# A change to a kernel

A Trainium2 kernel in Tile for eight cores. Each change is traced through the code before it is run; then its result is given, and at the end why.

## The inputs

From the reference program:

~~~python
kernel_name = 'mk_conv_seq_d1_conv_nchw256_40551f'
~~~

The reference program's inputs, by name, type and shape, before any split over the cores:

~~~text
x: bfloat16 [16, 256, 96, 96]
L0_conv_prototypes: bfloat16 [1, 16, 256]
L0_conv_pos_embed: bfloat16 [1, 256, 64, 64]
L0_conv_q_w: bfloat16 [256, 256]
L0_conv_q_b: bfloat16 [256]
L0_conv_k_w: bfloat16 [256, 256]
L0_conv_k_b: bfloat16 [256]
L0_conv_v_w: bfloat16 [256, 256]
L0_conv_v_b: bfloat16 [256]
L0_conv_out_w: bfloat16 [256, 256]
L0_conv_out_b: bfloat16 [256]
L0_conv_dw_w: bfloat16 [256, 1, 3, 3]
L0_conv_bn_g: bfloat16 [256]
L0_conv_bn_b: bfloat16 [256]
L0_conv_bn_mean: bfloat16 [256]
L0_conv_bn_var: bfloat16 [256]
L0_conv_gn_g: bfloat16 [256]
L0_conv_gn_b: bfloat16 [256]
~~~

## The kernel

This version passes the check below.

~~~python
import numpy as np
import ml_dtypes
import concourse.bass as bass
from concourse import mybir
from concourse.expressions_rust import smax, smin
from concourse.libnrt import PhysicalAddress
from concourse.replica_groups import get_dma_mask_from_physical, logical_to_physical_core_id
BF = mybir.dt.bfloat16
F32 = mybir.dt.float32
ACT = mybir.ActivationFunctionType
ALU = mybir.AluOpType
AX = mybir.AxisListType
ET = mybir.EngineType
NCORES = 8
B, C, H, W, P = 16, 256, 96, 96, 16
HW = H * W
AB = [1, 2, 3, 4, 5, 6, 7, 8, 0]
NA = len(AB)
SR = H // NCORES
SP_ = SR * W
NSL = 4
UQ = HW // 2
DEPTH = 3
NWARM = 10
EPS = 1e-5
SCALE = C ** -0.5
def input_shard_spec():
    return {}
def _consts():
    ident = np.eye(128, dtype=np.float32)
    s0 = np.zeros((128, 98), np.float32)
    s1 = np.zeros((128, 98), np.float32)
    for w in range(96):
        s0[w, w + 1] = 1
        s1[w, w] = 1
    u6 = np.zeros((128, 96), np.float32)
    for w in range(96):
        k, r = divmod(w, 3)
        for j, v in {0: ((2 * k - 1, 1), (2 * k, 5)), 1: ((2 * k, 3), (2 * k + 1, 3)),
                     2: ((2 * k + 1, 5), (2 * k + 2, 1))}[r]:
            u6[min(max(j, 0), 63), w] += v
    e = np.zeros((128, 2, 256), np.float32)
    mo = np.zeros((128, 2), np.float32)
    for j in range(2):
        for r in range(4):
            dy = r - j
            for p in range(P):
                if 0 <= dy <= 2:
                    e[dy * 3 + 0, j, r * 16 + p] = 1
                    e[dy * 3 + 1, j, 64 + r * 16 + p] = 1
                    e[dy * 3 + 2, j, 128 + r * 16 + p] = 1
                if dy == 1:
                    mo[64 + r * 16 + p, j] = 1
    cb = np.concatenate([ident, s0, s1, u6, e.reshape(128, 512)], axis=1).astype(ml_dtypes.bfloat16)
    blk = np.kron(np.eye(4, dtype=np.float32), np.ones((32, 32), np.float32)) / (32.0 * HW)
    cf = np.concatenate([blk, mo], axis=1).astype(np.float32)
    m = np.ones((8, 14), np.float32)
    m[0, 0] = 0
    m[7, 13] = 0
    return cb, cf, m
def kernel(tc, ins, outs):
    nc = tc.nc
    out = outs[0]
    x = ins["x"]
    I = {k[len("L0_conv_"):]: v for k, v in ins.items() if k.startswith("L0_conv_")}
    cbn, cfn, mn = _consts()
    cb_d = nc.inline_tensor(cbn, name="cst_b")
    cf_d = nc.inline_tensor(cfn, name="cst_f")
    m_d = nc.inline_tensor(mn, name="cst_m")
    from contextlib import ExitStack
    with ExitStack() as es:
        sb = es.enter_context(tc.sbuf_pool(name="sb", bufs=1))
        wk = es.enter_context(tc.sbuf_pool(name="wk", bufs=2))
        pcv = es.enter_context(tc.psum_pool(name="pcv", bufs=2))
        py = es.enter_context(tc.psum_pool(name="py", bufs=1))
        pm = es.enter_context(tc.psum_pool(name="pm", bufs=2))
        pid = nc.sync.partition_id()
        pida = nc.scalar.partition_id()
        slots = [sb.tile([128, HW], BF, name=f"slot{k}") for k in range(NSL)]
        xB = sb.tile([128, 2, HW], BF, name="xB")
        xA = [sb.tile([128, 2, 14, W], BF, name=f"xA{b}") for b in range(NA)]
        stx = [sb.tile([128, 16], F32, name=f"stx{b}") for b in range(NA)]
        rst = [sb.tile([128, 8, 16], F32, name=f"rst{b}") for b in range(NA)]
        PLA = sb.tile([96, 15, 16], BF, name="PLA")
        PLB = sb.tile([96, 8, SR * 16], BF, name="PLB")
        cb = sb.tile([128, cbn.shape[1]], BF, name="cb")
        cf = sb.tile([128, cfn.shape[1]], F32, name="cf")
        mA = sb.tile([96, 14], F32, name="mA")
        prot = sb.tile([16, C], BF, name="prot")
        imB = sb.tile([128, 48, 98], BF, name="imB")
        scratch, off = imB[:].rearrange("p a b -> p (a b)"), [0]
        def carve(*shape):
            n = int(np.prod(shape))
            v = scratch[:, off[0]:off[0] + n]
            off[0] += n + n % 2
            if len(shape) == 2:
                return v.rearrange("p (a b) -> p a b", b=shape[1])
            return v.rearrange("p (a b c) -> p a b c", b=shape[1], c=shape[2])
        kw, qw, vw, ow = carve(2, C), carve(2, C), carve(2, C), carve(2, C)
        posA = carve(2, 10, 64)
        Msb, owT = carve(2, C), carve(2, C)
        dwr = sb.tile([128, 2, 9], BF, name="dwr")
        obr = sb.tile([1, C], BF, name="obr")
        names = ["k_b", "q_b", "v_b", "bn_g", "bn_b", "bn_mean", "bn_var", "gn_g", "gn_b"]
        vc = sb.tile([128, len(names), 2], BF, name="vc")
        ident, S0, S1, U6 = cb[:, 0:128], cb[0:96, 128:226], cb[0:96, 226:324], cb[0:64, 324:420]
        E = [cb[0:9, 420 + 256 * j:676 + 256 * j] for j in range(2)]
        blk, mo = cf[:, 0:128], [cf[:, 128 + j:129 + j] for j in range(2)]
        xr = x.rearrange("b (h p) r w -> b p h r w", p=128)
        xrow = x.rearrange("b c r w -> (b c r) w")
        posr = I["pos_embed"].rearrange("o (h p) i j -> (o p) h i j", p=128)
        w2 = lambda n: I[n].rearrange("(h p) e -> p h e", p=128)
        v2 = lambda n: I[n].rearrange("(h p) -> p h", p=128)
        def load_strip(b):
            if AB[b]:
                src = xrow[bass.ds(pid * SR + (AB[b] * C * H - 1), C * H), :].rearrange("(h p r) w -> p h r w", p=128, r=H)
                nc.sync.dma_start(out=xA[b][:], in_=src[:, :, 0:14, :])
            else:
                top = smax(pid * SR - 1, 0)
                bot = smin(pid * SR + SR, H - 1)
                nc.sync.dma_start(out=xA[b][:, :, 1:13, :], in_=xr[0][:, :, bass.ds(pid * SR, SR), :])
                nc.sync.dma_start(out=xA[b][:, :, 0:1, :], in_=xr[0][:, :, bass.ds(top, 1), :])
                nc.sync.dma_start(out=xA[b][:, :, 13:14, :], in_=xr[0][:, :, bass.ds(bot, 1), :])
        nc.sync.dma_start(out=kw, in_=w2("k_w"))
        nc.scalar.dma_start(out=qw, in_=w2("q_w"))
        nc.sync.dma_start(out=prot[:], in_=I["prototypes"][0])
        nc.scalar.dma_start(out=cb[:], in_=cb_d[:, :])
        nc.sync.dma_start(out=posA[:, :, 1:9, :], in_=posr[:, :, bass.ds(pid * 8, 8), :])
        nc.scalar.dma_start(out=posA[:, :, 0:1, :], in_=posr[:, :, bass.ds(smax(pida * 8 - 1, 0), 1), :])
        nc.scalar.dma_start(out=posA[:, :, 9:10, :], in_=posr[:, :, bass.ds(smin(pida * 8 + 8, 63), 1), :])
        load_strip(0)
        nc.sync.dma_start(out=mA[:], in_=m_d[bass.ds(pid, 1), :].broadcast_to([96, 14]))
        nc.scalar.dma_start(out=ow, in_=w2("out_w"))
        nc.scalar.dma_start(out=vw, in_=w2("v_w"))
        with nc.allow_non_contiguous_dma("vectors"):
            for i, n in enumerate(names):
                nc.gpsimd.dma_start(out=vc[:, i, :], in_=v2(n))
                if i == 2:
                    nc.gpsimd.dma_start(out=obr[:], in_=I["out_b"].rearrange("(o c) -> o c", o=1))
                    nc.gpsimd.dma_start(out=dwr[:], in_=I["dw_w"].rearrange("(h p) o a b -> p h (o a b)", p=128))
        nc.sync.dma_start(out=cf[:], in_=cf_d[:, :])
        for b in range(1, NA):
            load_strip(b)
        mhalf = sb.tile([128, 2], F32, name="mhalf")
        nc.vector.memset(mhalf[:], -0.5)
        nc.gpsimd.memset(xB[:, 0, :].bitcast(F32), 0.0)
        ENG = {ET.PE, ET.DVE, ET.Activation, ET.Pool}
        es.enter_context(tc.manual_schedule(engines=ENG))
        ones = sb.tile([1, 128], BF, name="ones")
        nc.vector.memset(ones[:], 1.0)
        for b in range(NA):
            nc.vector.memset(stx[b][:], 0.0)
        kb_bc = sb.tile([128, 2, 16], BF, name="kb_bc")
        vb_bc = sb.tile([128, 2, 128], BF, name="vb_bc")
        protT = sb.tile([128, 2, 16], BF, name="protT")
        t = pm.tile([128, 2, 16], BF, name="pm")
        for h in range(2):
            nc.tensor.transpose(t[:, h, :], prot[:, h * 128:(h + 1) * 128], ident[0:16, 0:16])
        nc.vector.tensor_copy(out=protT[:], in_=t[:])
        nc.vector.tensor_copy(out=kb_bc[:], in_=vc[:, 0, :].unsqueeze(2).broadcast_to([128, 2, 16]))
        tM = [pm.tile([128, C], F32, name="pm") for h in range(2)]
        for h in range(2):
            for d in range(2):
                nc.tensor.matmul(tM[h][:], lhsT=kw[:, d, h * 128:(h + 1) * 128], rhs=qw[:, d, :], start=d == 0, stop=d == 1)
        nc.vector.tensor_copy(out=Msb[:, 0, :], in_=tM[0][:])
        nc.scalar.copy(out=Msb[:, 1, :], in_=tM[1][:])
        AT = sb.tile([128, 2, 16], BF, name="AT")
        Mq = sb.tile([128, 2], BF, name="Mq")
        a0 = sb.tile([1, 16], BF, name="a0")
        ta = pm.tile([128, 2, 16], F32, name="pm")
        for h in range(2):
            cs = slice(h * 128, (h + 1) * 128)
            for d in range(2):
                nc.tensor.matmul(ta[:, h, :], lhsT=qw[:, d, cs], rhs=kb_bc[:, d, :], start=d == 0, stop=False)
            for d in range(2):
                nc.tensor.matmul(ta[:, h, :], lhsT=Msb[:, d, cs], rhs=protT[:, d, :], start=False, stop=d == 1)
        nc.vector.tensor_scalar(out=AT[:], in0=ta[:], scalar1=SCALE, scalar2=None, op0=ALU.mult)
        tq = pm.tile([128, 2], F32, name="pm")
        for h in range(2):
            for d in range(2):
                nc.tensor.matmul(tq[:, h:h + 1], lhsT=kw[:, d, h * 128:(h + 1) * 128], rhs=vc[:, 1, d:d + 1], start=d == 0, stop=d == 1)
        nc.scalar.copy(out=Mq[:], in_=tq[:])
        ta = pm.tile([1, 16], F32, name="pm")
        for d in range(2):
            nc.tensor.matmul(ta[:], lhsT=vc[:, 1, d:d + 1], rhs=kb_bc[:, d, :], start=d == 0, stop=False)
        for d in range(2):
            nc.tensor.matmul(ta[:], lhsT=Mq[:, d:d + 1], rhs=protT[:, d, :], start=False, stop=d == 1)
        nc.vector.tensor_scalar(out=a0[:], in0=ta[:], scalar1=SCALE, scalar2=None, op0=ALU.mult)
        t = pm.tile([64, 10, 16], F32, name="pm")
        for i in range(10):
            for h in range(2):
                nc.tensor.matmul(t[:, i, :], lhsT=posA[:, h, i, :], rhs=AT[:, h, :], start=not (i or h), stop=False)
        nc.tensor.matmul(t[:], lhsT=ones[:, 0:64], rhs=a0[:].unsqueeze(1).broadcast_to([1, 10, 16]), start=False, stop=True)
        GA = sb.tile([64, 160], BF, name="GA")
        nc.vector.tensor_copy(out=GA[:], in_=t[:].rearrange("p i q -> p (i q)"))
        def logits(bs):
            lg = pm.tile([96, 14 * len(bs), 16], F32, name="pm")
            for k, b in enumerate(bs):
                for r in range(14):
                    for h in range(2):
                        nc.tensor.matmul(lg[:, 14 * k + r, :], lhsT=xA[b][:, h, r, :], rhs=AT[:, h, :],
                                         start=not (k or r or h), stop=False)
            return lg
        def add_position(lg, n):
            for k in range(n):
                nc.tensor.matmul(lg[:, 14 * k:14 * k + 14, :].rearrange("p r q -> p (r q)"), lhsT=ident[0:96, 0:96],
                                 rhs=PLA[:, 0:14, :].rearrange("p r q -> p (r q)"), start=False, stop=k == n - 1)
        lg0 = logits([0])
        t = pm.tile([96, 160], F32, name="pm")
        nc.tensor.matmul(t[:], lhsT=U6, rhs=GA[:], start=True, stop=True)
        t6 = sb.tile([96, 5, 2, 16], F32, name="t6")
        nc.vector.tensor_scalar(out=t6[:].rearrange("p a b q -> p (a b q)"), in0=t[:], scalar1=1.0 / 36, scalar2=None, op0=ALU.mult)
        t3 = sb.tile([96, 4, 16], F32, name="t3")
        plv = PLA[:].rearrange("p (k r) q -> p k r q", r=3)
        nc.vector.tensor_scalar(out=t3[:], in0=t6[:, 1:5, 0, :], scalar1=3.0, scalar2=None, op0=ALU.mult)
        nc.vector.scalar_tensor_tensor(out=plv[:, :, 0, :], in0=t6[:, :, 0, :], scalar=5.0, in1=t6[:, :, 1, :], op0=ALU.mult, op1=ALU.add)
        nc.vector.scalar_tensor_tensor(out=plv[:, :, 1, :], in0=t6[:, :, 1, :], scalar=5.0, in1=t6[:, :, 0, :], op0=ALU.mult, op1=ALU.add)
        nc.vector.scalar_tensor_tensor(out=plv[:, 0:4, 2, :], in0=t6[:, 0:4, 1, :], scalar=3.0, in1=t3[:], op0=ALU.mult, op1=ALU.add)
        add_position(lg0, 1)
        def soft1(lg, n, k=0):
            L = wk.tile([96, 28, 16], F32, name="L")
            s = wk.tile([96, 28], F32, name="s")
            nc.vector.tensor_reduce(out=s[:, 0:n], in_=lg[:, 0:n], axis=AX.X, op=ALU.max)
            nc.vector.tensor_tensor(out=L[:, 0:n], in0=lg[:, 0:n], in1=s[:, 0:n].unsqueeze(2).broadcast_to([96, n, 16]), op=ALU.subtract)
            nc.scalar.activation(out=L[:, 0:n], in_=L[:, 0:n], func=ACT.Exp)
            return L
        def soft2(L, n, attn_out, mask=None):
            r_ = wk.tile([96, 28], F32, name="rr")
            nc.vector.tensor_reduce(out=r_[:, 0:n], in_=L[:, 0:n], axis=AX.X, op=ALU.add)
            nc.vector.reciprocal(out=r_[:, 0:n], in_=r_[:, 0:n])
            if mask is not None:
                for k in range(0, n, 14):
                    nc.vector.tensor_tensor(out=r_[:, k:k + 14], in0=r_[:, k:k + 14], in1=mask, op=ALU.mult)
            nc.vector.tensor_tensor(out=attn_out, in0=L[:, 0:n], in1=r_[:, 0:n].unsqueeze(2).broadcast_to([96, n, 16]), op=ALU.mult)
        vf = sb.tile([128, len(names), 2], F32, name="vf")
        inv = sb.tile([128, 2], F32, name="inv")
        beta = sb.tile([128, 2], F32, name="beta")
        dws = sb.tile([128, 2, 9], BF, name="dws")
        dwT = sb.tile([9, C], BF, name="dwT")
        protR = sb.tile([128, 2, 8, 16], BF, name="protR")
        M2 = sb.tile([128, 2, C], BF, name="M2")
        nc.vector.tensor_copy(out=vb_bc[:], in_=vc[:, 2, :].unsqueeze(2).broadcast_to([128, 2, 128]))
        nc.vector.tensor_copy(out=protR[:], in_=protT[:].unsqueeze(2).broadcast_to([128, 2, 8, 16]))
        for d in range(2):
            t = pm.tile([128, 2, 128], BF, name="pm")
            for c in range(2):
                nc.tensor.transpose(t[:, c, :], ow[:, c, d * 128:(d + 1) * 128], ident)
            nc.scalar.copy(out=owT[:, d, :], in_=t[:].rearrange("p c q -> p (c q)"))
        L0 = soft1(lg0, 14)
        for h in range(2):
            t = pm.tile([128, C], F32, name="pm")
            for d in range(2):
                nc.tensor.matmul(t[:], lhsT=vw[:, d, h * 128:(h + 1) * 128], rhs=owT[:, d, :], start=d == 0, stop=d == 1)
            nc.scalar.copy(out=M2[:, h, :], in_=t[:])
        nc.vector.tensor_copy(out=vf[:], in_=vc[:])
        nc.gpsimd.tensor_scalar(out=inv[:], in0=vf[:, 6, :], scalar1=EPS, scalar2=None, op0=ALU.add)
        nc.gpsimd.tensor_tensor(out=inv[:], in0=inv[:], in1=mhalf[:], op=ALU.pow)
        att0 = wk.tile([96, 28, 16], BF, name="attnA")
        soft2(L0, 14, att0[:, 0:14], mask=mA[:])
        nc.vector.tensor_tensor(out=inv[:], in0=inv[:], in1=vf[:, 3, :], op=ALU.mult)
        nc.vector.tensor_tensor(out=dws[:], in0=dwr[:], in1=inv[:].unsqueeze(2).broadcast_to([128, 2, 9]), op=ALU.mult)
        tv_ = pm.tile([128, C], F32, name="pm")
        for d in range(2):
            nc.tensor.matmul(tv_[:], lhsT=protR[:, d].rearrange("p a q -> p (a q)"), rhs=M2[:, d, :], start=d == 0, stop=False)
        for d in range(2):
            nc.tensor.matmul(tv_[:], lhsT=vb_bc[:, d, :], rhs=owT[:, d, :], start=False, stop=False)
        nc.tensor.matmul(tv_[:], lhsT=ones[:], rhs=obr[:], start=False, stop=True)
        VR = sb.tile([128, C], F32, name="VR")
        nc.scalar.copy(out=VR[:], in_=tv_[:])
        t = pm.tile([9, 2, 128], BF, name="pm")
        for h in range(2):
            nc.tensor.transpose(t[:, h, :], dws[:, h, :], ident)
        nc.vector.tensor_copy(out=dwT[:], in_=t[:].rearrange("p h q -> p (h q)"))
        W1, W2, WO = [], [], []
        tw = []
        for j in range(2):
            t = pcv.tile([128, 2, 512], F32, name="cv")
            nc.tensor.matmul(t[:, 0, 0:C], lhsT=E[j][:, 0:128], rhs=dwT[:], start=True, stop=True)
            nc.tensor.matmul(t[:, 1, 0:C], lhsT=E[j][:, 128:256], rhs=dwT[:], start=True, stop=True)
            tw.append(t)
        warm = py.tile([128, 2, 512], F32, name="yp")
        for k in range(NWARM):
            nc.tensor.matmul(warm[:, k % 2, :], lhsT=ident, rhs=xA[0][:, 0, 0:6, :].rearrange("p r w -> p (r w)")[:, 0:512],
                             start=True, stop=True)
        for j in range(2):
            w12 = sb.tile([128, 2, C], BF, name=f"w12_{j}")
            wo = sb.tile([128, C], BF, name=f"wo_{j}")
            nc.vector.tensor_tensor(out=w12[:], in0=tw[j][:, :, 0:C], in1=VR[:].unsqueeze(1).broadcast_to([128, 2, C]), op=ALU.mult)
            nc.scalar.activation(out=wo[:], in_=VR[:], func=ACT.Copy, scale=mo[j])
            W1.append(w12[:, 0, :])
            W2.append(w12[:, 1, :])
            WO.append(wo)
        nc.vector.tensor_tensor(out=beta[:], in0=inv[:], in1=vf[:, 5, :], op=ALU.mult)
        nc.vector.tensor_tensor(out=beta[:], in0=vf[:, 4, :], in1=beta[:], op=ALU.subtract)
        nc.gpsimd.memset(xB[:, 1, :].bitcast(F32), 0.0)
        bsrc = xr.rearrange("b p h r w -> b p h (r w)")[bass.ds(pid + (NA - 1), 1)]
        for q in range(4):
            cs = slice(q * 24 * W, (q + 1) * 24 * W)
            nc.sync.dma_start(out=xB[:, :, cs], in_=bsrc[:, :, :, cs].rearrange("o p h f -> (o p) h f"), cond=pid > 0)
        def softmax(rows, pl, attn_out):
            n = len(rows)
            lg = pm.tile([96, n, 16], F32, name="pm")
            for r in range(n):
                for h in range(2):
                    nc.tensor.matmul(lg[:, r, :], lhsT=rows[r][h], rhs=AT[:, h, :], start=not (r or h), stop=False)
            nc.tensor.matmul(lg[:].rearrange("p r q -> p (r q)"), lhsT=ident[0:96, 0:96], rhs=pl.rearrange("p r q -> p (r q)"),
                             start=False, stop=True)
            soft2(soft1(lg, n), n, attn_out)
        def im2col(attn, im, g0, ng):
            t = pm.tile([128, ng, 98], F32, name="pm")
            for g in range(ng):
                a = attn[:, 2 * (g0 + g):2 * (g0 + g) + 4, :].rearrange("p r q -> p (r q)")
                nc.tensor.matmul(t[0:64, g, :], lhsT=a, rhs=S0, start=True, stop=True)
                nc.tensor.matmul(t[64:128, g, :], lhsT=a, rhs=S1, start=True, stop=True)
            nc.scalar.copy(out=im[:, g0:g0 + ng, :], in_=t[:])
        def conv_pe(im, h, xv, g0, ng):
            hs = slice(h * 128, (h + 1) * 128)
            n = ng * W
            cv = pcv.tile([128, 2, 512], F32, name="cv")
            yp = py.tile([128, 2, 512], F32, name="yp")
            i0, i2 = im[:, g0:g0 + ng, 0:96], im[:, g0:g0 + ng, 2:98]
            for j in range(2):
                nc.tensor.matmul(cv[:, j, 0:n], lhsT=W1[j][:, hs], rhs=i0, start=True, stop=False)
                nc.tensor.matmul(cv[:, j, 0:n], lhsT=W2[j][:, hs], rhs=i2, start=False, stop=True)
            for j in range(2):
                nc.tensor.matmul(yp[:, j, 0:n], lhsT=ident, rhs=xv[:, g0:g0 + ng, j, :], start=True, stop=False)
                nc.tensor.matmul(yp[:, j, 0:n], lhsT=WO[j][:, hs], rhs=i0, start=False, stop=True)
            return cv, yp, h, xv, g0, ng
        def conv_post(c, acc, hook=lambda: None):
            cv, yp, h, xv, g0, ng = c
            n = ng * W
            g = wk.tile([128, 2, 384], BF, name="g")
            nc.scalar.activation(out=g[:, :, 0:n], in_=cv[:, :, 0:n], func=ACT.Gelu, bias=beta[:, h:h + 1])
            for j in range(2):
                nc.vector.scalar_tensor_tensor(
                    out=xv[:, g0:g0 + ng, j, :], in0=yp[:, j, 0:n].rearrange("p (g w) -> p g w", w=W), scalar=1.0,
                    in1=g[:, j, 0:n].rearrange("p (g w) -> p g w", w=W), op0=ALU.mult, op1=ALU.add, accum_out=acc[:, j:j + 1])
                hook()
        def affine(mean, msq, gamma, shift, sc, pool_pow):
            I32 = mybir.dt.int32
            m, v, a, b_ = (sc[:, k] for k in range(4))
            tt, ts, stt = nc.vector.tensor_tensor, nc.vector.tensor_scalar, nc.vector.scalar_tensor_tensor
            nc.vector.tensor_copy(out=m, in_=mean)
            yield
            tt(out=v, in0=m, in1=m, op=ALU.mult)
            yield
            stt(out=v, in0=msq, scalar=EPS, in1=v, op0=ALU.add, op1=ALU.subtract)
            yield
            if pool_pow:
                nc.gpsimd.tensor_scalar(out=v, in0=v, scalar1=EPS, scalar2=None, op0=ALU.max)
                nc.gpsimd.tensor_tensor(out=a, in0=v, in1=mhalf[:], op=ALU.pow)
            else:
                ts(out=v, in0=v, scalar1=EPS, scalar2=None, op0=ALU.max)
                yield
                ts(out=a.bitcast(I32), in0=v.bitcast(I32), scalar1=1, scalar2=None, op0=ALU.arith_shift_right)
                yield
                ts(out=a.bitcast(I32), in0=a.bitcast(I32), scalar1=-1.0, scalar2=float(0x5F3759DF), op0=ALU.mult, op1=ALU.add)
                yield
                for _ in range(3):
                    tt(out=b_, in0=a, in1=a, op=ALU.mult)
                    yield
                    stt(out=b_, in0=b_, scalar=-0.5, in1=v, op0=ALU.mult, op1=ALU.mult)
                    yield
                    stt(out=a, in0=b_, scalar=1.5, in1=a, op0=ALU.add, op1=ALU.mult)
                    yield
            tt(out=a, in0=a, in1=gamma, op=ALU.mult)
            yield
            tt(out=b_, in0=m, in1=a, op=ALU.mult)
            yield
            tt(out=b_, in0=shift, in1=b_, op=ALU.subtract)
            yield
        junk = sb.tile([128, SP_], BF, name="junk")
        yA = [xA[b][:, :, 1:13, :].rearrange("p h r w -> p h (r w)") for b in range(NA)]
        NU = 2 * NA
        NSUB = 2 * NSL
        grp = [list(range(8))]
        nsem = 1 + NA + 4 + NSL + NU + 2 * NSUB
        with tc.collective(replica_groups=grp, shared_outs=[PLB[:], *(r[:] for r in rst), *(s[:] for s in slots)], sems=nsem) as cc:
            it = iter(cc.sems)
            take = lambda n: [next(it) for _ in range(n)]
            s_pl, = take(1)
            s_st, s_first, s_land, s_open = take(NA), take(4), take(NSL), take(NU)
            s_sub, s_credit = take(NSUB), take(NSUB)
            inc = cc.remote_dma_broadcast_einops(PLB[:], PLA[:, 1:13, :].rearrange("p r q -> p (r q)"), remote_sem=s_pl,
                                                 repeat="R p f -> S p R f")
            cc.wait_inc(s_pl, inc, acquire=[PLB[:]])
            outr = out.rearrange("b (h p) r w -> b h p (r w)", p=128)
            def route(arm, to):
                src = arm.pa.phys % 128
                dst = logical_to_physical_core_id(arm.logical - arm.logical % 8 + to, arm.node_id_4)
                pa = PhysicalAddress.from_phys(dst, node_id=arm.node_id_4)
                m = get_dma_mask_from_physical(src, dst)
                assert m.bit_count() == (16 if (to or arm.logical) % 8 < 4 else 8), (arm, to)
                return dict(pid=pa.pnc, routing_id=pa.rid), m
            def columns(at):
                im = wk.tile([128, 6, 98], BF, name="imA")
                im2col(at, im, 0, 3)
                im2col(at, im, 3, 3)
                return im
            def finish(bs):
                nb = len(bs)
                tot = wk.tile([128, 8], F32, name="tot")
                for i, b in enumerate(bs):
                    nc.vector.tensor_reduce(out=tot[:, 4 * i:4 * i + 4], in_=rst[b][:].rearrange("p r (k q) -> p k r q", q=4),
                                            axis=AX.XY, op=ALU.add)
                    yield
                t = pm.tile([128, 4 * nb], F32, name="pm")
                nc.tensor.matmul(t[:], lhsT=blk, rhs=tot[:, 0:4 * nb], start=True, stop=True)
                yield
                tv = t[:].rearrange("p (b h k) -> p b h k", h=2, k=2)
                sct = wk.tile([128, 4, 4], F32, name="sc")
                sc = sct[:, :, 0:2 * nb].rearrange("p k (b h) -> p k b h", h=2)
                bc = lambda v: v.unsqueeze(1).broadcast_to([128, nb, 2])
                yield from affine(tv[:, :, :, 0], tv[:, :, :, 1], bc(vf[:, 7, :]), bc(vf[:, 8, :]), sc, bs == [0])
                for i, b in enumerate(bs):
                    for h in range(2):
                        nc.vector.tensor_scalar(out=yA[b][:, h, :], in0=yA[b][:, h, :], scalar1=sct[:, 2, 2 * i + h:2 * i + h + 1],
                                                scalar2=sct[:, 3, 2 * i + h:2 * i + h + 1], op0=ALU.mult, op1=ALU.add)
                        yield
            def stats_send(b):
                inc = cc.remote_dma_broadcast_einops(rst[b][:], stx[b][:], remote_sem=s_st[b], repeat="R p f -> S p R f")
                cc.wait_inc(s_st[b], inc, acquire=[rst[b][:]])
            strips = lambda u: slots[u % NSL][:, SP_:8 * SP_]
            def open_slot(b):
                for u in (2 * b, 2 * b + 1):
                    if u >= NSL:
                        inc = cc.remote_sem_update_broadcast(s_open[u], release=[strips(u)]).ins.remote_sem_inc()
                        cc.wait_inc(s_open[u], inc, block_collective=True)
            def incs(r):
                return 16 if r < 4 else 8
            arrivals = sum(incs(r) for r in range(1, 8))
            def arm_strip(arm, b, stores):
                rank = arm.logical % 8
                npc = 2 if b == 0 else 1
                n = SP_ // npc
                if rank:
                    to, m = route(arm, 0)
                for h in range(2):
                    u = 2 * b + h
                    land = slots[u % NSL][:, SP_:8 * SP_].rearrange("p (r f) -> p r f", r=7)
                    if rank:
                        for k in range(npc):
                            cc.remote_dma(land[:, rank - 1, k * n:(k + 1) * n], yA[b][:, h, k * n:(k + 1) * n],
                                          remote_sem=s_first[2 * h + k] if b == 0 else s_land[u % NSL], dma_engine_mask=m, **to)
                    else:
                        o = outr[AB[b], h]
                        store(stores, o[:, 0:SP_], yA[b][:, h, :])
                        for k in range(npc):
                            src = land[:, :, k * n:(k + 1) * n]
                            cc.wait_inc(s_first[2 * h + k] if b == 0 else s_land[u % NSL], arrivals, acquire=[src])
                            store(stores, o[:, SP_:].rearrange("p (r f) -> p r f", r=7)[:, :, k * n:(k + 1) * n], src)
            def store(stores, dst, src):
                ins = nc.sync.dma_start(out=dst, in_=src)
                if len(stores) >= DEPTH:
                    tc.add_manual_dep(ins.ins, stores[-DEPTH].ins.name,
                                      mybir.DependencyInfo(mybir.DependencyClass.Sync, mybir.DependencyReason.DATA),
                                      reason="few stores queued, so that a slot's release is not behind them")
                stores.append(ins)
            units = [(h, s, q) for h in range(2) for s in (1, 4, 2, 6, 3, 5, 7) for q in range(2)]
            def arm_units(arm, stores):
                rank = arm.logical % 8
                if rank:
                    to, m = route(arm, 0)
                for v, (h, s, q) in enumerate(units):
                    k = v % NSUB
                    land = slots[k // 2][:, (k % 2) * UQ:(k % 2 + 1) * UQ]
                    if rank == s:
                        cc.wait_inc(s_credit[k], 1, block_collective=True)
                        cc.remote_dma(land, xB[:, h, q * UQ:(q + 1) * UQ], remote_sem=s_sub[k], dma_engine_mask=m, **to)
                    elif not rank:
                        to, m = route(arm, s)
                        cc.remote_sem_update(s_credit[k], dma_engine_mask=m & -m, release=[land], **to)
                        cc.wait_inc(s_sub[k], incs(s), acquire=[land])
                        store(stores, outr[s + (NA - 1), h][:, q * UQ:(q + 1) * UQ], land)
            def send_strip(b):
                open_slot(b)
                for arm in tc.SwitchCoreId([ET.Pool, ET.SP]):
                    arm_strip(arm, b, [])
            ims = {0: columns(att0)}
            ats = {}
            running = []
            def hook(n=1):
                for _ in range(n):
                    if running and next(running[0], running) is running:
                        running.pop(0)
            def drain():
                while running:
                    hook()
            blks = [(h, q) for h in range(2) for q in range(2)]
            groups = {1: [2, 3], 3: [4, 5], 5: [6, 7], 7: [8]}
            lg1 = None
            for b in range(NA):
                xv = [xA[b][:, h, 1:13, :].rearrange("p (g j) w -> p g j w", j=2) for h in range(2)]
                st = stx[b][:].rearrange("p (h k q) -> p h k q", h=2, k=2)
                def square(k):
                    h, q = blks[k]
                    nc.scalar.activation(out=junk[:, 0:SP_ // 2], in_=yA[b][:, h, q * (SP_ // 2):(q + 1) * (SP_ // 2)], func=ACT.Square,
                                         accum_out=st[:, h, 1, q:q + 1])
                c = conv_pe(ims[b], 0, xv[0], 0, 3)
                for k in range(4):
                    nxt = conv_pe(ims[b], blks[k + 1][0], xv[blks[k + 1][0]], 3 * blks[k + 1][1], 3) if k < 3 else None
                    h, q = blks[k]
                    conv_post(c, st[:, h, 0, 2 * q:2 * q + 2], hook)
                    c = nxt
                    if k:
                        square(k - 1)
                    if b == 0 and k == 0:
                        lg1 = logits([1])
                        add_position(lg1, 1)
                    if b == 0 and k == 3:
                        square(3)
                        stats_send(0)
                        L1 = soft1(lg1, 14)
                        at1 = wk.tile([96, 28, 16], BF, name="attnA")
                        soft2(L1, 14, at1[:, 0:14], mask=mA[:])
                        ats[1] = at1[:, 0:14]
                        ims[1] = columns(ats[1])
                    if b == 1 and k == 1:
                        running.append(finish([0]))
                        drain()
                        send_strip(0)
                    if b in groups and k == 1:
                        bs = groups[b]
                        n = 14 * len(bs)
                        lg = logits(bs)
                        add_position(lg, len(bs))
                        Lg = soft1(lg, n)
                    if b in groups and k == 2:
                        at = wk.tile([96, 28, 16], BF, name="attnA")
                        soft2(Lg, n, at[:, 0:n], mask=mA[:])
                        ats.update({m: at[:, 14 * i:14 * i + 14] for i, m in enumerate(bs)})
                if b:
                    if b + 1 < NA:
                        ims[b + 1] = columns(ats[b + 1])
                    square(3)
                    stats_send(b)
                if b == 2:
                    running.append(finish([1]))
                    drain()
                    send_strip(1)
                if b in (3, 5, 7):
                    running.append(finish([b - 1, b]))
                if b == 4:
                    drain()
                    send_strip(2)
                    send_strip(3)
                if b == 6:
                    drain()
                    send_strip(4)
            running.append(finish([NA - 1]))
            drain()
            at = sb.tile([96, 98, 16], BF, name="attnB")
            nc.vector.memset(at[:, 0:1, :], 0.0)
            nc.vector.memset(at[:, 97:98, :], 0.0)
            pl = PLB[:].rearrange("p a (r q) -> p (a r) q", q=16)
            for q in range(4):
                rows = [[xB[:, h, r * W:(r + 1) * W] for h in range(2)] for r in range(24 * q, 24 * q + 24)]
                softmax(rows, pl[:, 24 * q:24 * q + 24, :], at[:, 1 + 24 * q:25 + 24 * q, :])
            for g in range(12):
                im2col(at, imB, 4 * g, 4)
            for h in range(2):
                sums = wk.tile([128, 24], F32, name="sums")
                sq = wk.tile([128, 12], F32, name="sq")
                st2 = wk.tile([128, 2], F32, name="st2")
                xv = xB[:, h, :].rearrange("p (g j w) -> p g j w", j=2, w=W)
                c = conv_pe(imB, h, xv, 0, 4)
                for g in range(12):
                    conv_post(c, sums[:, 2 * g:2 * g + 2])
                    if g < 11:
                        c = conv_pe(imB, h, xv, 4 * g + 4, 4)
                    nc.scalar.activation(out=junk[:, 0:8 * W], in_=xB[:, h, g * 8 * W:(g + 1) * 8 * W], func=ACT.Square,
                                         accum_out=sq[:, g:g + 1])
                nc.vector.tensor_reduce(out=st2[:, 0:1], in_=sums[:], axis=AX.X, op=ALU.add)
                nc.vector.tensor_reduce(out=st2[:, 1:2], in_=sq[:], axis=AX.X, op=ALU.add)
                t = pm.tile([128, 2], F32, name="pm")
                nc.tensor.matmul(t[:], lhsT=blk, rhs=st2[:], start=True, stop=True)
                sc = wk.tile([128, 4, 1], F32, name="scB")
                for _ in affine(t[:, 0:1], t[:, 1:2], vf[:, 7, h:h + 1], vf[:, 8, h:h + 1], sc, False):
                    pass
                for q in range(2):
                    cs = slice(q * UQ, (q + 1) * UQ)
                    nc.vector.tensor_scalar(out=xB[:, h, cs], in0=xB[:, h, cs], scalar1=sc[:, 2, 0:1], scalar2=sc[:, 3, 0:1],
                                            op0=ALU.mult, op1=ALU.add)
            for b in range(5, NA):
                send_strip(b)
            for arm in tc.SwitchCoreId([ET.Pool, ET.SP]):
                arm_units(arm, [])
~~~

## The check

Each version is built for the chip and then run in the instruction-level simulator with its race detector on. The run must end, and the outputs must be finite and agree with the reference within bounds. A version can fail by a data race, a semaphore race, a deadlock, NaN or inf, wrong values, a read of memory that it has not written, or a refusal by the build. The simulator fills memory that was never written with NaN and refuses most reads of bytes that still belong to an earlier tile. Tile gives a tile its slot at its first write; tiles of one tag take their slots in the order in which the code first writes them, while other ready work may be reordered; a deadlock over slots is found when the kernel is built. The race detector takes semaphore waits and drains, with what follows from them, as order. Queue order serves between TensorE's matmuls and transposes, except in the row-tile case below; on another engine it does not order a compute instruction's write after an earlier compute instruction's read, whatever the distance. It also counts as data races, when nothing orders them, two engines on one PSUM bank and 32-partition quadrant, reads included; two matmuls from different row tiles of one tiling mode into one bank and quadrant; and two Pool instructions in which different Q7 cores both read or both write the same 16 partitions, the cores being counted from each operand's start partition. A wait on an engine's compute instruction covers its earlier compute instructions. Most reads of SBUF or PSUM bytes last written under another tensor's name are refused, padding included.

## Change 1, to the kernel above

~~~diff
--- before.py
+++ after.py
@@ -21,7 +21,7 @@
 NSL = 4
 UQ = HW // 2
 DEPTH = 3
-NWARM = 10
+FILL = [10] + [0] * 8
 EPS = 1e-5
 SCALE = C ** -0.5
 def input_shard_spec():
@@ -143,7 +143,6 @@
             load_strip(b)
         mhalf = sb.tile([128, 2], F32, name="mhalf")
         nc.vector.memset(mhalf[:], -0.5)
-        nc.gpsimd.memset(xB[:, 0, :].bitcast(F32), 0.0)
         ENG = {ET.PE, ET.DVE, ET.Activation, ET.Pool}
         es.enter_context(tc.manual_schedule(engines=ENG))
         ones = sb.tile([1, 128], BF, name="ones")
@@ -205,7 +204,6 @@
             for k in range(n):
                 nc.tensor.matmul(lg[:, 14 * k:14 * k + 14, :].rearrange("p r q -> p (r q)"), lhsT=ident[0:96, 0:96],
                                  rhs=PLA[:, 0:14, :].rearrange("p r q -> p (r q)"), start=False, stop=k == n - 1)
-        lg0 = logits([0])
         t = pm.tile([96, 160], F32, name="pm")
         nc.tensor.matmul(t[:], lhsT=U6, rhs=GA[:], start=True, stop=True)
         t6 = sb.tile([96, 5, 2, 16], F32, name="t6")
@@ -216,7 +214,6 @@
         nc.vector.scalar_tensor_tensor(out=plv[:, :, 0, :], in0=t6[:, :, 0, :], scalar=5.0, in1=t6[:, :, 1, :], op0=ALU.mult, op1=ALU.add)
         nc.vector.scalar_tensor_tensor(out=plv[:, :, 1, :], in0=t6[:, :, 1, :], scalar=5.0, in1=t6[:, :, 0, :], op0=ALU.mult, op1=ALU.add)
         nc.vector.scalar_tensor_tensor(out=plv[:, 0:4, 2, :], in0=t6[:, 0:4, 1, :], scalar=3.0, in1=t3[:], op0=ALU.mult, op1=ALU.add)
-        add_position(lg0, 1)
         def soft1(lg, n, k=0):
             L = wk.tile([96, 28, 16], F32, name="L")
             s = wk.tile([96, 28], F32, name="s")
@@ -241,25 +238,30 @@
         M2 = sb.tile([128, 2, C], BF, name="M2")
         nc.vector.tensor_copy(out=vb_bc[:], in_=vc[:, 2, :].unsqueeze(2).broadcast_to([128, 2, 128]))
         nc.vector.tensor_copy(out=protR[:], in_=protT[:].unsqueeze(2).broadcast_to([128, 2, 8, 16]))
+        lg0 = logits([0])
+        add_position(lg0, 1)
+        L0 = soft1(lg0, 14)
         for d in range(2):
-            t = pm.tile([128, 2, 128], BF, name="pm")
+            t = pcv.tile([128, 2, 128], BF, name="cv")
             for c in range(2):
                 nc.tensor.transpose(t[:, c, :], ow[:, c, d * 128:(d + 1) * 128], ident)
             nc.scalar.copy(out=owT[:, d, :], in_=t[:].rearrange("p c q -> p (c q)"))
-        L0 = soft1(lg0, 14)
         for h in range(2):
-            t = pm.tile([128, C], F32, name="pm")
+            t = pcv.tile([128, C], F32, name="cv")
             for d in range(2):
                 nc.tensor.matmul(t[:], lhsT=vw[:, d, h * 128:(h + 1) * 128], rhs=owT[:, d, :], start=d == 0, stop=d == 1)
             nc.scalar.copy(out=M2[:, h, :], in_=t[:])
         nc.vector.tensor_copy(out=vf[:], in_=vc[:])
         nc.gpsimd.tensor_scalar(out=inv[:], in0=vf[:, 6, :], scalar1=EPS, scalar2=None, op0=ALU.add)
         nc.gpsimd.tensor_tensor(out=inv[:], in0=inv[:], in1=mhalf[:], op=ALU.pow)
+        lg1 = logits([1])
+        add_position(lg1, 1)
+        nc.vector.tensor_tensor(out=inv[:], in0=inv[:], in1=vf[:, 3, :], op=ALU.mult)
+        nc.vector.tensor_tensor(out=dws[:], in0=dwr[:], in1=inv[:].unsqueeze(2).broadcast_to([128, 2, 9]), op=ALU.mult)
         att0 = wk.tile([96, 28, 16], BF, name="attnA")
         soft2(L0, 14, att0[:, 0:14], mask=mA[:])
-        nc.vector.tensor_tensor(out=inv[:], in0=inv[:], in1=vf[:, 3, :], op=ALU.mult)
-        nc.vector.tensor_tensor(out=dws[:], in0=dwr[:], in1=inv[:].unsqueeze(2).broadcast_to([128, 2, 9]), op=ALU.mult)
-        tv_ = pm.tile([128, C], F32, name="pm")
+        L1 = soft1(lg1, 14)
+        tv_ = pcv.tile([128, C], F32, name="cv")
         for d in range(2):
             nc.tensor.matmul(tv_[:], lhsT=protR[:, d].rearrange("p a q -> p (a q)"), rhs=M2[:, d, :], start=d == 0, stop=False)
         for d in range(2):
@@ -267,21 +269,19 @@
         nc.tensor.matmul(tv_[:], lhsT=ones[:], rhs=obr[:], start=False, stop=True)
         VR = sb.tile([128, C], F32, name="VR")
         nc.scalar.copy(out=VR[:], in_=tv_[:])
-        t = pm.tile([9, 2, 128], BF, name="pm")
+        t = pcv.tile([9, 2, 128], BF, name="cv")
         for h in range(2):
             nc.tensor.transpose(t[:, h, :], dws[:, h, :], ident)
         nc.vector.tensor_copy(out=dwT[:], in_=t[:].rearrange("p h q -> p (h q)"))
+        at1 = wk.tile([96, 28, 16], BF, name="attnA")
+        soft2(L1, 14, at1[:, 0:14], mask=mA[:])
         W1, W2, WO = [], [], []
         tw = []
         for j in range(2):
-            t = pcv.tile([128, 2, 512], F32, name="cv")
+            t = py.tile([128, 2, 512], F32, name="yp") if j else pcv.tile([128, 2, 512], F32, name="cv")
             nc.tensor.matmul(t[:, 0, 0:C], lhsT=E[j][:, 0:128], rhs=dwT[:], start=True, stop=True)
             nc.tensor.matmul(t[:, 1, 0:C], lhsT=E[j][:, 128:256], rhs=dwT[:], start=True, stop=True)
             tw.append(t)
-        warm = py.tile([128, 2, 512], F32, name="yp")
-        for k in range(NWARM):
-            nc.tensor.matmul(warm[:, k % 2, :], lhsT=ident, rhs=xA[0][:, 0, 0:6, :].rearrange("p r w -> p (r w)")[:, 0:512],
-                             start=True, stop=True)
         for j in range(2):
             w12 = sb.tile([128, 2, C], BF, name=f"w12_{j}")
             wo = sb.tile([128, C], BF, name=f"wo_{j}")
@@ -292,20 +292,11 @@
             WO.append(wo)
         nc.vector.tensor_tensor(out=beta[:], in0=inv[:], in1=vf[:, 5, :], op=ALU.mult)
         nc.vector.tensor_tensor(out=beta[:], in0=vf[:, 4, :], in1=beta[:], op=ALU.subtract)
-        nc.gpsimd.memset(xB[:, 1, :].bitcast(F32), 0.0)
+        nc.gpsimd.memset(xB[:].rearrange("p h f -> p (h f)").bitcast(F32), 0.0)
         bsrc = xr.rearrange("b p h r w -> b p h (r w)")[bass.ds(pid + (NA - 1), 1)]
         for q in range(4):
             cs = slice(q * 24 * W, (q + 1) * 24 * W)
             nc.sync.dma_start(out=xB[:, :, cs], in_=bsrc[:, :, :, cs].rearrange("o p h f -> (o p) h f"), cond=pid > 0)
-        def softmax(rows, pl, attn_out):
-            n = len(rows)
-            lg = pm.tile([96, n, 16], F32, name="pm")
-            for r in range(n):
-                for h in range(2):
-                    nc.tensor.matmul(lg[:, r, :], lhsT=rows[r][h], rhs=AT[:, h, :], start=not (r or h), stop=False)
-            nc.tensor.matmul(lg[:].rearrange("p r q -> p (r q)"), lhsT=ident[0:96, 0:96], rhs=pl.rearrange("p r q -> p (r q)"),
-                             start=False, stop=True)
-            soft2(soft1(lg, n), n, attn_out)
         def im2col(attn, im, g0, ng):
             t = pm.tile([128, ng, 98], F32, name="pm")
             for g in range(ng):
@@ -313,12 +304,15 @@
                 nc.tensor.matmul(t[0:64, g, :], lhsT=a, rhs=S0, start=True, stop=True)
                 nc.tensor.matmul(t[64:128, g, :], lhsT=a, rhs=S1, start=True, stop=True)
             nc.scalar.copy(out=im[:, g0:g0 + ng, :], in_=t[:])
-        def conv_pe(im, h, xv, g0, ng):
+        def conv_pe(im, h, xv, g0, ng, fill=0):
             hs = slice(h * 128, (h + 1) * 128)
             n = ng * W
             cv = pcv.tile([128, 2, 512], F32, name="cv")
             yp = py.tile([128, 2, 512], F32, name="yp")
             i0, i2 = im[:, g0:g0 + ng, 0:96], im[:, g0:g0 + ng, 2:98]
+            for k in range(fill):
+                nc.tensor.matmul(cv[:, k % 2, :], lhsT=ident, rhs=xA[0][:, 0, 0:6, :].rearrange("p r w -> p (r w)")[:, 0:512],
+                                 start=True, stop=True)
             for j in range(2):
                 nc.tensor.matmul(cv[:, j, 0:n], lhsT=W1[j][:, hs], rhs=i0, start=True, stop=False)
                 nc.tensor.matmul(cv[:, j, 0:n], lhsT=W2[j][:, hs], rhs=i2, start=False, stop=True)
@@ -476,7 +470,7 @@
                 open_slot(b)
                 for arm in tc.SwitchCoreId([ET.Pool, ET.SP]):
                     arm_strip(arm, b, [])
-            ims = {0: columns(att0)}
+            ims = {0: columns(att0), 1: columns(at1)}
             ats = {}
             running = []
             def hook(n=1):
@@ -488,7 +482,6 @@
                     hook()
             blks = [(h, q) for h in range(2) for q in range(2)]
             groups = {1: [2, 3], 3: [4, 5], 5: [6, 7], 7: [8]}
-            lg1 = None
             for b in range(NA):
                 xv = [xA[b][:, h, 1:13, :].rearrange("p (g j) w -> p g j w", j=2) for h in range(2)]
                 st = stx[b][:].rearrange("p (h k q) -> p h k q", h=2, k=2)
@@ -496,7 +489,7 @@
                     h, q = blks[k]
                     nc.scalar.activation(out=junk[:, 0:SP_ // 2], in_=yA[b][:, h, q * (SP_ // 2):(q + 1) * (SP_ // 2)], func=ACT.Square,
                                          accum_out=st[:, h, 1, q:q + 1])
-                c = conv_pe(ims[b], 0, xv[0], 0, 3)
+                c = conv_pe(ims[b], 0, xv[0], 0, 3, FILL[b])
                 for k in range(4):
                     nxt = conv_pe(ims[b], blks[k + 1][0], xv[blks[k + 1][0]], 3 * blks[k + 1][1], 3) if k < 3 else None
                     h, q = blks[k]
@@ -504,18 +497,10 @@
                     c = nxt
                     if k:
                         square(k - 1)
-                    if b == 0 and k == 0:
-                        lg1 = logits([1])
-                        add_position(lg1, 1)
                     if b == 0 and k == 3:
                         square(3)
                         stats_send(0)
-                        L1 = soft1(lg1, 14)
-                        at1 = wk.tile([96, 28, 16], BF, name="attnA")
-                        soft2(L1, 14, at1[:, 0:14], mask=mA[:])
-                        ats[1] = at1[:, 0:14]
-                        ims[1] = columns(ats[1])
-                    if b == 1 and k == 1:
+                    if b == 1 and k == 2:
                         running.append(finish([0]))
                         drain()
                         send_strip(0)
@@ -553,23 +538,44 @@
             nc.vector.memset(at[:, 0:1, :], 0.0)
             nc.vector.memset(at[:, 97:98, :], 0.0)
             pl = PLB[:].rearrange("p a (r q) -> p (a r) q", q=16)
+            def logits_B(q):
+                lg = pm.tile([96, 24, 16], F32, name="pm")
+                for r in range(24):
+                    for h in range(2):
+                        nc.tensor.matmul(lg[:, r, :], lhsT=xB[:, h, (24 * q + r) * W:(24 * q + r + 1) * W], rhs=AT[:, h, :],
+                                         start=not (r or h), stop=False)
+                nc.tensor.matmul(lg[:].rearrange("p r q -> p (r q)"), lhsT=ident[0:96, 0:96],
+                                 rhs=pl[:, 24 * q:24 * q + 24, :].rearrange("p r q -> p (r q)"), start=False, stop=True)
+                return lg
+            lgs = [logits_B(0), logits_B(1)]
+            Ls = [soft1(lgs[0], 24)]
             for q in range(4):
-                rows = [[xB[:, h, r * W:(r + 1) * W] for h in range(2)] for r in range(24 * q, 24 * q + 24)]
-                softmax(rows, pl[:, 24 * q:24 * q + 24, :], at[:, 1 + 24 * q:25 + 24 * q, :])
-            for g in range(12):
-                im2col(at, imB, 4 * g, 4)
+                if q < 3:
+                    Ls.append(soft1(lgs[q + 1], 24))
+                if q < 2:
+                    lgs.append(logits_B(q + 2))
+                soft2(Ls[q], 24, at[:, 1 + 24 * q:25 + 24 * q, :])
+            cols = lambda g: im2col(at, imB, 4 * g, 4)
+            cols(0)
+            cols(1)
             for h in range(2):
                 sums = wk.tile([128, 24], F32, name="sums")
                 sq = wk.tile([128, 12], F32, name="sq")
                 st2 = wk.tile([128, 2], F32, name="st2")
                 xv = xB[:, h, :].rearrange("p (g j w) -> p g j w", j=2, w=W)
+                def square(g):
+                    nc.scalar.activation(out=junk[:, 0:8 * W], in_=xB[:, h, g * 8 * W:(g + 1) * 8 * W], func=ACT.Square,
+                                         accum_out=sq[:, g:g + 1])
                 c = conv_pe(imB, h, xv, 0, 4)
                 for g in range(12):
+                    if h == 0 and g < 10:
+                        cols(g + 2)
+                    nxt = conv_pe(imB, h, xv, 4 * g + 4, 4) if g < 11 else None
                     conv_post(c, sums[:, 2 * g:2 * g + 2])
-                    if g < 11:
-                        c = conv_pe(imB, h, xv, 4 * g + 4, 4)
-                    nc.scalar.activation(out=junk[:, 0:8 * W], in_=xB[:, h, g * 8 * W:(g + 1) * 8 * W], func=ACT.Square,
-                                         accum_out=sq[:, g:g + 1])
+                    c = nxt
+                    if g:
+                        square(g - 1)
+                square(11)
                 nc.vector.tensor_reduce(out=st2[:, 0:1], in_=sums[:], axis=AX.X, op=ALU.add)
                 nc.vector.tensor_reduce(out=st2[:, 1:2], in_=sq[:], axis=AX.X, op=ALU.add)
                 t = pm.tile([128, 2], F32, name="pm")
~~~

### Trace

1. Hunks in order.
   - `NWARM` becomes `FILL = [10] + [0] * 8`, nine entries.
   - The early Pool memset of `xB[:, 0, :]` goes; a later one covers all of `xB`.
   - `lg0` and its position matmul move after the U6 product and the `PLA` writes (tag pm).
   - The set-up tiles for `owT`, `M2`, `tv_` and `dwT` move from tag pm to tag cv.
   - `lg1`, `L1`, `at1` move into the set-up; `inv`/`dws` move ahead of `soft2(L0…)`.
   - `tw[1]` takes tag yp; the warm tile goes; fill matmuls enter `conv_pe` on `cv`.
   - `ims` starts with two entries; the b == 0 code for lg1 goes; `finish([0])` moves from k == 1 to k == 2.
   - Batch B: `logits_B` pipelined over four quarters, `cols` interleaved, `conv_pe` ahead of `conv_post`, `square` one trip late.

2. PSUM space. Tag cv is sized by `[128, 2, 512]` F32, 4 KiB or two banks, times 2 = four banks. yp is two banks, pm two. The total is eight, as before; the smaller tiles fit in a cv slot, and `t` of `[9, 2, 128]` BF is 512 bytes.

3. Can the in-order engines block each other in the set-up? pm first writes run GA's `t`, U6's `t`, `lg0`, `lg1`.
   - `lg0` needs GA's slot, freed by `tensor_copy(out=GA[:]…)`; `lg1` needs U6's, freed by the `t6` scaling. Both are earlier on DVE.
   - `add_position(lg0, 1)` reads `PLA`, rows 0 to 13, written by the three `plv` instructions traced above it (row 14 is not read).
   - ACT order is exp of L0, two owT copies, two M2 copies, exp of L1, VR. PE order is logits0, transposes, M2, logits1, tv_, dws transposes, tw.
   - exp of L0 waits only for logits0 through DVE; M2 waits for owT copies; exp of L1 waits for logits1, which follow M2's matmuls. VR waits for tv_, which waits for the M2 copies ahead of exp L1.
   - DVE: soft1 of L0, vf, the inv product (Pool pow, which needs only vf and mhalf), dws, soft2 L0, soft1 L1, the dwT copy, soft2 L1, w12. Every partner is upstream, so no cycle forms.

4. cv tiles by first write: owT d=0, d=1, M2 h=0, h=1, tv_, dwT's `t`, `tw[0]`, first conv `cv`, second. `tw[0]` and the first `cv` need the two slots that VR's copy and dwT's copy free; the second needs w12_0. None of these releases depends on a later PE instruction. `tw[1]` in yp is freed by w12_1, before the first strip `yp`.

5. Do the fill matmuls leave anything in a sum? They write `cv[:, k % 2, :]`, 512 columns, each with `start=True`. The W1 matmul on columns 0:288 also has `start=True`, which clears the bank's bits and overwrites; the Trainium skill's PSUM page states that of first_mm. Gelu reads `0:n`, n = 288. The moving operand is `xA[0]` rows 0 to 5, 576 values cut to 512, loaded by `load_strip(0)`; conv_post of batch 0 writes rows 1 to 5 later. The stationary `ident` has K = 128, so there is one row tile.

6. Names. `at1` rows 0:14 are written by `soft2(L1, 14, at1[:, 0:14]…)`. `columns(at1)` reads at most rows 2·5 to 2·5+3 = 13. `ats[1]` is no longer set, yet `ims[b + 1] = columns(ats[b + 1])` sits under `if b:`, so the first key is 2, set at b = 1, k = 2. The removed `softmax` and `lg1 = None` have no user left.

7. wk tags with two slots. attnA: att0, at1, then the group tile at b = 1, after `columns(att0)`. imA: `ims[0]`, `ims[1]`, then `ims[2]` at the end of b = 1, when batch 0's convs are finished users. L: L0, L1, then Lg; L0's last reader is the earlier soft2.

8. The moved `finish([0])`. At b = 1, k = 1 `lg` is taken and released by `soft1(lg, n)`. At k = 2 the finish tile takes a pm slot, and is read by affine on DVE. Does the order of remote operations change? stats_send(0) is at the end of b = 0, send_strip(0) still precedes stats_send(1), on every core alike. `open_slot(0)` does nothing, since u is 0 or 1, below NSL. soft2 of Lg comes after the strip's scaling on DVE and waits on nothing of Pool's later sends.

9. `xB`. The memset writes 18432 bf16 as 9216 F32 words, both halves contiguous. The conditional loads are traced after it, so the write order is tracked. Is any `xB` access between the old and new memset positions? None is printed. Core 0 keeps zeros, as before. Start partition is 0, so each Q7 core stays on its own partitions.

10. B logits. pm: lgs[0], lgs[1] fill both slots. `soft1(lgs[0])` precedes the loop; trip 0 does soft1(lgs[1]), then logits_B(2) into lgs[0]'s slot, then soft2(Ls[0]). Trip 1: soft1(lgs[2]) needs the L slot of Ls[0], freed by that soft2; logits_B(3) uses lgs[1]'s slot. Trip 2: soft1(lgs[3]) uses Ls[1]'s slot, freed in trip 1. Trip 3: soft2(Ls[3]) only. Indices stay below 4; rows reach 24·3+23 = 95; `at` rows 1 to 96 are filled, 0 and 97 zeroed. Each lg is 1536 bytes, one bank.

11. B convolution. cols(0), cols(1) come first, trip g issues cols(g + 2) for g below 10, ending at 11, before conv g + 1. So conv_pe(4g + 4) always reads columns already traced as written. `t` is 4·98·4 = 1568 bytes.

12. Could putting conv_pe of the next block ahead of conv_post lock yp, which has one slot? PE waits at the next `yp` for DVE's two instructions of trip g. These need gelu g, on ACT behind the copy of cols(g + 2). That copy needs im2col matmuls which PE issues before the blocked conv. cv's second slot was freed by gelu g − 1. The loop closes without a cycle; at g = 11 `nxt` is None.

13. Squares. square(g − 1) runs after conv_post(g − 1), and square(11) closes the row, so all twelve `sq` columns and 24 `sums` columns are written before the reductions. `square` reads the current `sq` and `h`. The in-place rows of group g − 1 are not touched by conv g + 1.

14. Weighing. The riskiest new access is the single `yp` slot asked for ahead of `conv_post` in B; the order of im2col before `nxt = conv_pe(…)`, and gelu needing only `cv`, closes it. Next is cv's reuse in the set-up, closed by step 4. No fault stands on the printed lines, so the version is expected to pass.

Verdict before the run: it passes the check (chance of passing: 88 in 100).

### Result

The version passed the check.

## Why change 1 passed

A near version deadlocked:

~~~text
concourse.bass_interp.DeadlockException: Deadlock detected!
Tile yp_9394 (needed by I-9399, InstMatmult from kernel.py::320) is waiting for a slot of tag 'yp' (without tag= or offset=, a tile's tag is its name) of pool 'py' (bufs=1); all of that tag's slots are held by yp_9384.
If the tiles on a line above must be live at the same time, raise bufs= for their tag or give some of them another tag.
Core 0, ins I-9400, InstMatmult from kernel.py::321 deadlocked waiting for instruction I-9399, InstMatmult from kernel.py::320 to start in instruction I-9400
[cut]
~~~

From that version to this one:

~~~diff
--- before.py
+++ after.py
@@ -569,7 +569,7 @@
                 c = conv_pe(imB, h, xv, 0, 4)
                 for g in range(12):
-                    nxt = conv_pe(imB, h, xv, 4 * g + 4, 4) if g < 11 else None
                     if h == 0 and g < 10:
                         cols(g + 2)
+                    nxt = conv_pe(imB, h, xv, 4 * g + 4, 4) if g < 11 else None
                     conv_post(c, sums[:, 2 * g:2 * g + 2])
                     c = nxt
~~~

The likeliest break is the single `yp` slot (`py` has `bufs=1`) in the whole-image convolution, where `nxt = conv_pe(...)` now comes before `conv_post(c, ...)`. Its first `yp` matmul must wait until the two `scalar_tensor_tensor` instructions of trip g have read the old `yp`. Those need the Gelu of trip g on ACT. The printed order puts `cols(g + 2)` first, so PE has already issued the im2col matmuls when it blocks; the `nc.scalar.copy` ahead of the Gelu can finish, the Gelu runs on the already computed `cv`, DVE releases `yp`, and PE goes on.

The near version has the two lines the other way round. PE then stops at `yp` with the im2col matmuls of `cols(g + 2)` behind it; ACT's copy waits for them, the Gelu queues behind the copy, and DVE never frees `yp`. The message names `yp_9394` waiting while `yp_9384` holds all slots; that these are `nxt` and `c` of trip 0 is likely. The deciding rule, one slot plus issue order kept by `manual_schedule` on PE, ACT and DVE, comes from the code and the message. The kernel before the change was protected by running all `im2col` calls before the loop and `conv_post` before the next `conv_pe`.

On a chip. No chip run of this version is shown, and a pass in the simulator leaves that open.

The trace in hindsight. The forecast was right. Step 12 decided it: it posed the `yp` question, followed PE, ACT and DVE round the ring, and rested on "im2col matmuls which PE issues before the blocked conv", exactly the order that the near version reverses. The pass also settles, for the build and the simulator only, the slot orders of steps 3, 4, 7 and 10, the moved `finish([0])` of step 8 and the single memset of `xB` in step 9. No step rested on a left-out line.

To carry over. When the next block's matmuls are moved ahead of the current block's post-processing and the output tag has one slot, check that everything queued on the other engines ahead of the releasing instructions depends only on matmuls issued before the one that blocks.
